# Final linear layer, normalisation and store moved to batch-on-partition layout, with bias and count sums folded into the matmuls

A Trainium2 kernel in raw Bass, reviewed for correctness before it was run.

## The reference

~~~python
import numpy as np
import jax
import jax.numpy as jnp
def _softmax(x, axis=-1):
    return jax.nn.softmax(x, axis=axis)
def _gelu(x):
    return jax.nn.gelu(x, approximate=True)
def _silu(x):
    return jax.nn.silu(x)
def _sigmoid(x):
    return jax.nn.sigmoid(x)
def _layernorm(x, axis=-1, eps=1e-05):
    m = jnp.mean(x, axis=axis, keepdims=True)
    v = jnp.var(x, axis=axis, keepdims=True)
    return (x - m) / jnp.sqrt(v + eps)
def _scatter_add(tgt, idx, src, axis=0):
    return tgt.at[idx].add(src)
def _segment_sum(src, seg, n):
    return jax.ops.segment_sum(src, seg, n)
kernel_name = 'mk_rec_standalone_d1_rec_r8_39cea7'
def setup_inputs(seed: int=0):
    np.random.seed(seed)
    _w = jnp.asarray
    def _rec_inputs():
        import jax
        import jax.numpy as jnp
        _rk = jax.random.key(seed)
        r_rate_idx = jax.random.randint(jax.random.fold_in(_rk, 1), (2048,), 0, 6, jnp.int32)
        r_genre_idx = jax.random.randint(jax.random.fold_in(_rk, 2), (2048, 25), 0, 2, jnp.int32)
        r_director_idx = jax.random.randint(jax.random.fold_in(_rk, 3), (2048, 2186), 0, 2, jnp.int32)
        r_actors_idx = jax.random.randint(jax.random.fold_in(_rk, 4), (2048, 8030), 0, 2, jnp.int32)
        return (r_rate_idx, r_genre_idx, r_director_idx, r_actors_idx)
    r_rate_idx, r_genre_idx, r_director_idx, r_actors_idx = _rec_inputs()
    def _L0_rec_setup():
        import jax, jax.numpy as jnp
        import numpy as np
        NUM_RATE, NUM_GENRE, NUM_DIRECTOR, NUM_ACTOR = (6, 25, 2186, 8030)
        EMB_DIM = 64
        B = 2048
        def _multihot_emb(idx_int, W):
            x = idx_int.astype(jnp.float32)
            emb = jnp.einsum('bv,ev->be', x, W)
            return emb / jnp.sum(x, axis=1, keepdims=True)
        key = jax.random.key(seed)
        ks = jax.random.split(key, 10)
        rate_idx = jax.random.randint(ks[0], (B,), 0, NUM_RATE)
        genre_idx = jax.random.randint(ks[1], (B, NUM_GENRE), 0, 2)
        director_idx = jax.random.randint(ks[2], (B, NUM_DIRECTOR), 0, 2)
        actors_idx = jax.random.randint(ks[3], (B, NUM_ACTOR), 0, 2)
        emb_rate = jax.random.normal(ks[4], (NUM_RATE, EMB_DIM), jnp.float32)
        W_genre = jax.random.normal(ks[5], (EMB_DIM, NUM_GENRE), jnp.float32) / np.sqrt(NUM_GENRE)
        W_director = jax.random.normal(ks[6], (EMB_DIM, NUM_DIRECTOR), jnp.float32) / np.sqrt(NUM_DIRECTOR)
        W_actor = jax.random.normal(ks[7], (EMB_DIM, NUM_ACTOR), jnp.float32) / np.sqrt(NUM_ACTOR)
        W_lin = jax.random.normal(ks[8], (EMB_DIM, 4 * EMB_DIM), jnp.float32) / np.sqrt(4 * EMB_DIM)
        b_lin = jax.random.normal(ks[9], (EMB_DIM,), jnp.float32) * 0.01
        return {'rate_idx': rate_idx, 'genre_idx': genre_idx, 'director_idx': director_idx, 'actors_idx': actors_idx, 'emb_rate': emb_rate, 'W_genre': W_genre, 'W_director': W_director, 'W_actor': W_actor, 'W_lin': W_lin, 'b_lin': b_lin}
    _L0_rec_all = _L0_rec_setup()
    _L0_rec_in = {k: v for k, v in _L0_rec_all.items() if k in ('emb_rate', 'W_genre', 'W_director', 'W_actor', 'W_lin', 'b_lin')}
    del _L0_rec_all
    return {'r_rate_idx': r_rate_idx, 'r_genre_idx': r_genre_idx, 'r_director_idx': r_director_idx, 'r_actors_idx': r_actors_idx, 'L0_rec_emb_rate': _L0_rec_in['emb_rate'], 'L0_rec_W_genre': _L0_rec_in['W_genre'], 'L0_rec_W_director': _L0_rec_in['W_director'], 'L0_rec_W_actor': _L0_rec_in['W_actor'], 'L0_rec_W_lin': _L0_rec_in['W_lin'], 'L0_rec_b_lin': _L0_rec_in['b_lin']}
def reference(r_rate_idx, r_genre_idx, r_director_idx, r_actors_idx, L0_rec_emb_rate, L0_rec_W_genre, L0_rec_W_director, L0_rec_W_actor, L0_rec_W_lin, L0_rec_b_lin):
    import jax
    import jax.numpy as jnp
    def _L0_rec_ref(rate_idx, genre_idx, director_idx, actors_idx, emb_rate, W_genre, W_director, W_actor, W_lin, b_lin):
        import jax, jax.numpy as jnp
        import numpy as np
        NUM_RATE, NUM_GENRE, NUM_DIRECTOR, NUM_ACTOR = (6, 25, 2186, 8030)
        EMB_DIM = 64
        B = 2048
        def _multihot_emb(idx_int, W):
            x = idx_int.astype(jnp.float32)
            emb = jnp.einsum('bv,ev->be', x, W)
            return emb / jnp.sum(x, axis=1, keepdims=True)
        rate_emb = emb_rate[rate_idx]
        genre_emb = _multihot_emb(genre_idx, W_genre)
        director_emb = _multihot_emb(director_idx, W_director)
        actors_emb = _multihot_emb(actors_idx, W_actor)
        feats = jnp.concatenate((rate_emb, genre_emb, director_emb, actors_emb), axis=1)
        return jnp.einsum('bf,ef->be', feats, W_lin) + b_lin
    y = _L0_rec_ref(r_rate_idx, r_genre_idx, r_director_idx, r_actors_idx, L0_rec_emb_rate, L0_rec_W_genre, L0_rec_W_director, L0_rec_W_actor, L0_rec_W_lin, L0_rec_b_lin)
    return y
_drawn_inputs = setup_inputs
def setup_inputs(seed=0):
    import zlib
    import numpy as np
    out = dict(_drawn_inputs(seed))
    spreads = {}
    factors = {'L0_rec_W_director': 64.0, 'L0_rec_W_actor': 200.0}
    for name, (base, spread) in spreads.items():
        noise = np.random.default_rng([zlib.crc32(name.encode()), seed]).standard_normal(out[name].shape)
        drawn = base * np.exp(spread * noise) if base else spread * noise
        out[name] = jnp.asarray(drawn.astype(out[name].dtype))
    for name, factor in factors.items():
        out[name] = (out[name] * factor).astype(out[name].dtype)
    return out
~~~

## The kernel before

This version passed the check below.

~~~python
from contextlib import ExitStack
import concourse.bass as bass
from concourse import mybir
ALU = mybir.AluOpType
ACT = mybir.ActivationFunctionType
AX_X = mybir.AxisListType.X
BF16 = mybir.dt.bfloat16
F32 = mybir.dt.float32
I32 = mybir.dt.int32
U32 = mybir.dt.uint32
P = 128
E = 64
RATES, GENRES, DIRECTORS, ACTORS = 6, 25, 2186, 8030
BATCH = 2048
NQ = 4
COLS = BATCH // NQ
DIR_CHUNKS = DIRECTORS // P
DIR_TAIL = DIRECTORS - DIR_CHUNKS * P
ACT_CHUNKS = ACTORS // P
ACT_TAIL = ACTORS - ACT_CHUNKS * P
GENRE_AT = 96
CHUNKS = DIR_CHUNKS + 1 + ACT_CHUNKS
SLAB = 8
HALF = SLAB // 2
SLABS = CHUNKS // SLAB
SHARED = DIR_CHUNKS
assert CHUNKS % SLAB == 0 and ACT_TAIL <= GENRE_AT and GENRE_AT + GENRES <= P and DIR_CHUNKS == 2 * SLAB + 1
W_GENRE, W_DIRTAIL, W_STREAM = 0, 1, 2
WSLOTS = W_STREAM + CHUNKS
W_FIRST = W_STREAM + DIR_CHUNKS
PIECE = 16
W_PIECES = [(0, 10), (10, W_FIRST)] + [(at, min(at + PIECE, WSLOTS)) for at in range(W_FIRST, WSLOTS, PIECE)]
XRING = 5
BRING = 2
assert SLABS % XRING == 0 and SLABS % BRING == 0
WORDS = HALF * COLS // 2
FORBIDDEN = 0xFFFFFFFF ^ 0x3F803F80
GEN, DIR, ACTR = 0, 1, 2
def rec_head(nc, x_stream, x_dirtail, rate, w_all, emb_rate_t, w_lin_t, bias, out_t):
    with ExitStack() as ctx:
        def sb(name, shape, dt):
            return ctx.enter_context(nc.sbuf_tensor(name, shape, dt))
        def bank(name):
            return ctx.enter_context(nc.psum_tensor(name, [P, COLS], F32))
        def sem(name):
            return ctx.enter_context(nc.semaphore(name))
        x_raw = sb("x_raw", [P, XRING, 2, HALF * COLS], I32)
        x_bf = sb("x_bf", [P, BRING, 2, HALF * COLS], BF16)
        w32 = sb("w32", [P, WSLOTS, E], F32)
        w_parts = sb("w_parts", [P, WSLOTS, 4, E], BF16)
        tail_raw = sb("tail_raw", [DIR_TAIL, COLS], I32)
        tail_bf = sb("tail_bf", [DIR_TAIL, COLS], BF16)
        rate_i = sb("rate_i", [RATES, COLS], I32)
        onehot = sb("onehot", [RATES, COLS], F32)
        rate_wrap = sb("rate_wrap", [RATES, COLS], F32)
        row_no_i = sb("row_no_i", [RATES, 1], I32)
        row_no = sb("row_no", [RATES, 1], F32)
        emb_t = sb("emb_t", [E, RATES], F32)
        lin_rate = sb("lin_rate", [E, E], F32)
        lin_twice = sb("lin_twice", [P, 3, E], F32)
        lin_low = sb("lin_low", [P, 3, E], F32)
        rate_table = sb("rate_table", [RATES, E], F32)
        bias_sb = sb("bias_sb", [E, 1], F32)
        products = sb("products", [P, 2, 2, COLS], F32)
        him = products[:, 0]
        slo = products[:, 1]
        w_rest = products[:, :, :, :].rearrange("p a b n -> p a (b n)").rearrange("p a (s e) -> p a s e", e=E)
        inv = sb("inv", [E, 2, COLS], F32)
        term = sb("term", [E, COLS], F32)
        out_sb = sb("out_sb", [E, COLS], F32)
        seen = sb("seen", [P, 2, WORDS], U32)
        worst = sb("worst", [P, 1], F32)
        ones_f = sb("ones_f", [P, 1], F32)
        wide = sb("wide", [1, 1], I32)
        dir_hm, dir_sl = bank("dir_hm"), bank("dir_sl")
        gen_hm, gen_sl = bank("gen_hm"), bank("gen_sl")
        act_hm, act_sl = bank("act_hm"), bank("act_sl")
        lin0, lin1 = bank("lin0"), bank("lin1")
        landed = [[sem(f"x_landed_{r}_{h}") for h in range(2)] for r in range(XRING)]
        w_landed = [sem(f"w_landed_{i}") for i in range(2)]
        tail_landed, rate_landed, small_landed = sem("tail_landed"), sem("rate_landed"), sem("small_landed")
        conv = [sem("conv_by_vector"), sem("conv_by_scalar")]
        checked = sem("checked")
        used = sem("slabs_used")
        hi_done, rest_done, mid_done, lo_done = sem("hi_done"), sem("rest_done"), sem("mid_done"), sem("lo_done")
        tail_conv, tail_seen = sem("tail_conv"), sem("tail_seen")
        zeroed = sem("zeroed")
        pool_step = sem("pool_step")
        rate_step = sem("rate_step")
        onehot_ready = sem("onehot_ready")
        table_mm, table_ready = sem("table_mm"), sem("table_ready")
        dir_mm, gen_mm = sem("dir_mm"), sem("gen_mm")
        copied = sem("products_copied")
        sums_copied = sem("sums_copied")
        inverted = sem("sums_inverted")
        lin_mm = sem("linear_mm")
        merged = sem("merged")
        term_ready = sem("term_ready")
        out_done, out_free = sem("out_done"), sem("out_free")
        or_step, verdict_mm, verdict = sem("or_step"), sem("verdict_mm"), sem("verdict")
        started = {"pe": [used, dir_mm, lin_mm], "act": [copied], "dve": [checked, tail_seen, inverted, merged], "sp": [out_free]}
        def past(n):
            return n + 1
        block = ctx.enter_context(nc.Block())
        first_cols = W_FIRST * E
        @block.sync
        def _(sp):
            for signal in started["sp"]:
                sp.sem_inc(signal, 1)
            sp.dma_start(w32[:, 0:W_FIRST, :].rearrange("p s e -> p (s e)"), w_all[:, 0:first_cols]).then_inc(w_landed[0], 16)
            sp.dma_start(tail_raw[:, :], x_dirtail[:, 0:COLS]).then_inc(tail_landed, 16)
            sp.dma_start(rate_i[:, :], rate[:, 0:COLS].broadcast_to([RATES, COLS])).then_inc(rate_landed, 16)
            sp.dma_start(w32[:, W_FIRST:, :].rearrange("p s e -> p (s e)"), w_all[:, first_cols:]).then_inc(w_landed[1], 16)
            for r in range(XRING):
                for h in range(2):
                    sp.dma_start(x_raw[:, r, h, :], x_stream[r, h]).then_inc(landed[r][h], 16)
            def refill(q, s):
                for h in range(2):
                    sp.wait_ge(conv[h], q * SLABS + s + 1)
                    sp.dma_start(x_raw[:, s % XRING, h, :],
                                 x_stream[bass.ds(q * SLABS + s + XRING, 1), h].rearrange("s p n -> (s p) n")
                                 ).then_inc(landed[s % XRING][h], 16)
            def store(q):
                sp.wait_ge(merged, past(4 * q + 4))
                sp.dma_start(out_t[:, bass.ds(q * COLS, COLS)], out_sb[:, :]).then_inc(out_done, 16)
                sp.wait_ge(out_done, 16 * q + 16)
                sp.sem_inc(out_free, 1)
            with sp.Fori(0, NQ - 1) as q:
                for s in range(SLABS):
                    refill(q, s)
                store(q)
                sp.wait_ge(tail_conv, q + 1)
                sp.dma_start(tail_raw[:, :], x_dirtail[:, bass.ds((q + 1) * COLS, COLS)]).then_inc(tail_landed, 16)
                sp.wait_ge(onehot_ready, q + 1)
                sp.dma_start(rate_i[:, :], rate[:, bass.ds((q + 1) * COLS, COLS)].broadcast_to([RATES, COLS])
                             ).then_inc(rate_landed, 16)
            for s in range(SLABS - XRING):
                refill(NQ - 1, s)
            store(NQ - 1)
        @block.gpsimd
        def _(pool):
            nc.gpsimd.memset(w_parts[:, :, 2, :], 1.0).then_inc(pool_step, 1)
            pool.wait_ge(pool_step, 1)
            nc.gpsimd.memset(w_parts[GENRE_AT:P, W_STREAM + SHARED, 2, :], 0.0).then_inc(pool_step, 1)
            pool.wait_ge(pool_step, 2)
            for start in range(0, GENRE_AT, 32):
                nc.gpsimd.memset(w_parts[start:start + 32, W_GENRE, 2, :], 0.0).then_inc(pool_step, 1)
                pool.wait_ge(pool_step, 3 + start // 32)
            nc.gpsimd.memset(ones_f[:, :], 1.0).then_inc(pool_step, 1)
            pool.wait_ge(pool_step, 6)
            nc.gpsimd.memset(lin_low[0:E, :, :], 0.0).then_inc(pool_step, 1)
            pool.wait_ge(pool_step, 7)
            nc.gpsimd.iota(row_no_i[:, :], [[0, 1]], base=0, channel_multiplier=1).then_inc(pool_step, 1)
            pool.wait_ge(pool_step, 8)
            nc.gpsimd.tensor_copy(row_no[:, :], row_no_i[:, :]).then_inc(pool_step, 1)
            pool.wait_ge(pool_step, 9)
            for q in range(NQ):
                pool.wait_ge(rate_landed, 16 * q + 16)
                if q >= 1:
                    pool.wait_ge(lin_mm, past(4 * q))
                nc.gpsimd.tensor_copy(onehot[:, :], rate_i[:, :]).then_inc(rate_step, 1)
                pool.wait_ge(rate_step, 4 * q + 1)
                nc.gpsimd.tensor_scalar(rate_wrap[:, :], onehot[:, :], 0.0, float(RATES), ALU.is_lt, ALU.mult).then_inc(rate_step, 1)
                pool.wait_ge(rate_step, 4 * q + 2)
                nc.gpsimd.tensor_tensor(onehot[:, :], onehot[:, :], rate_wrap[:, :], ALU.add).then_inc(rate_step, 1)
                pool.wait_ge(rate_step, 4 * q + 3)
                nc.gpsimd.tensor_scalar(rate_wrap[:, :], onehot[:, :], 0.0, float(RATES - 1), ALU.max, ALU.min).then_inc(rate_step, 1)
                pool.wait_ge(rate_step, 4 * q + 4)
                nc.gpsimd.tensor_scalar(onehot[:, :], rate_wrap[:, :], row_no[:, 0:1], None, ALU.is_equal).then_inc(onehot_ready, 1)
        def group_copy(bank_hm, bank_sl, slot):
            nc.scalar.copy(slo[:, slot, :], bank_sl[:, :]).then_inc(sums_copied, 1)
            nc.scalar.copy(him[:, slot, :], bank_hm[:, :]).then_inc(copied, 1)
        @block.scalar
        def _(act):
            for signal in started["act"]:
                act.sem_inc(signal, 1)
            small = [(emb_t[:, :], emb_rate_t), (lin_rate[:, :], w_lin_t[0:E, :]), (bias_sb[:, :], bias)]
            for g in range(3):
                rows = w_lin_t[(g + 1) * E:(g + 2) * E, :]
                small += [(lin_twice[0:E, g, :], rows), (lin_twice[E:P, g, :], rows), (lin_low[E:P, g, :], rows)]
            for dst, src in small:
                act.dma_start(dst, src).then_inc(small_landed, 16)
            def piece_mid(i):
                lo, hi = W_PIECES[i]
                act.wait_ge(rest_done, i + 1)
                nc.scalar.copy(w_parts[:, lo:hi, 1, :], w_rest[:, i % 2, 0:hi - lo, :]).then_inc(mid_done, 1)
            for i, (lo, hi) in enumerate(W_PIECES):
                act.wait_ge(w_landed[int(lo >= W_FIRST)], 16)
                nc.scalar.copy(w_parts[:, lo:hi, 0, :], w32[:, lo:hi, :]).then_inc(hi_done, 1)
                if i >= 1:
                    piece_mid(i - 1)
            piece_mid(len(W_PIECES) - 1)
            with act.Fori(0, NQ) as q:
                act.wait_ge(tail_landed, 16 * q + 16)
                act.wait_ge(dir_mm, past(q))
                act.wait_ge(tail_seen, past(q))
                nc.scalar.copy(tail_bf[:, :], tail_raw[:, :]).then_inc(tail_conv, 1)
                for s in range(SLABS):
                    act.wait_ge(landed[s % XRING][1], (q * (SLABS // XRING) + s // XRING + 1) * 16)
                    if s >= BRING:
                        act.wait_ge(used, past(q * SLABS + s - BRING + 1))
                        act.wait_ge(checked, past(q * SLABS + s - BRING + 1))
                    else:
                        act.wait_ge(used, past(q * SLABS))
                        act.wait_ge(checked, past(q * SLABS))
                    nc.scalar.copy(x_bf[:, s % BRING, 1, :], x_raw[:, s % XRING, 1, :]).then_inc(conv[1], 1)
                    if s == 4:
                        act.wait_ge(dir_mm, past(q + 1))
                        act.wait_ge(lin_mm, past(4 * q))
                        act.wait_ge(inverted, past(3 * q))
                        group_copy(dir_hm, dir_sl, 0)
                        act.wait_ge(gen_mm, q + 1)
                        group_copy(gen_hm, gen_sl, 1)
                act.wait_ge(used, past((q + 1) * SLABS))
                act.wait_ge(lin_mm, past(4 * q + 2))
                act.wait_ge(inverted, past(3 * q + 1))
                group_copy(act_hm, act_sl, 0)
        @block.vector
        def _(dve):
            for signal in started["dve"]:
                dve.sem_inc(signal, 1)
            nc.vector.memset(seen[:, :, :], 0).then_inc(zeroed, 1)
            def piece_lo(i):
                lo, hi = W_PIECES[i]
                dve.wait_ge(mid_done, i + 1)
                nc.vector.tensor_tensor(w_parts[:, lo:hi, 3, :], w_rest[:, i % 2, 0:hi - lo, :], w_parts[:, lo:hi, 1, :],
                                        ALU.subtract).then_inc(lo_done, 1)
            for i, (lo, hi) in enumerate(W_PIECES):
                dve.wait_ge(hi_done, i + 1)
                if i >= 2:
                    dve.wait_ge(lo_done, i - 1)
                nc.vector.tensor_tensor(w_rest[:, i % 2, 0:hi - lo, :], w32[:, lo:hi, :], w_parts[:, lo:hi, 0, :],
                                        ALU.subtract).then_inc(rest_done, 1)
                if i >= 1:
                    piece_lo(i - 1)
            piece_lo(len(W_PIECES) - 1)
            dve.wait_ge(zeroed, 1)
            dve.wait_ge(table_mm, 1)
            nc.vector.tensor_copy(rate_table[:, :], lin0[0:RATES, 0:E]).then_inc(table_ready, 1)
            def add_term(q, order, bank_lin, slot, group):
                dve.wait_ge(lin_mm, past(4 * q + order + 1))
                dve.wait_ge(inverted, past(3 * q + group))
                nc.vector.tensor_tensor(term[:, :], bank_lin[0:E, :], inv[:, slot, :], ALU.mult).then_inc(term_ready, 1)
                dve.wait_ge(term_ready, 3 * q + group)
                dve.wait_ge(merged, past(4 * q + order))
                nc.vector.tensor_tensor(out_sb[:, :], out_sb[:, :], term[:, :], ALU.add).then_inc(merged, 1)
            with dve.Fori(0, NQ) as q:
                dve.wait_ge(tail_conv, q + 1)
                dve.wait_ge(checked, past(q * SLABS))
                tail_seen_words = seen[0:DIR_TAIL, 0, 0:COLS // 2]
                nc.vector.tensor_tensor(tail_seen_words, tail_seen_words, tail_bf[:, :].bitcast(U32),
                                        ALU.bitwise_or).then_inc(tail_seen, 1)
                dve.wait_ge(tail_seen, past(q + 1))
                for s in range(SLABS):
                    dve.wait_ge(landed[s % XRING][0], (q * (SLABS // XRING) + s // XRING + 1) * 16)
                    if s >= BRING:
                        dve.wait_ge(used, past(q * SLABS + s - BRING + 1))
                    else:
                        dve.wait_ge(used, past(q * SLABS))
                    dve.wait_ge(checked, past(q * SLABS + s))
                    nc.vector.tensor_copy(x_bf[:, s % BRING, 0, :], x_raw[:, s % XRING, 0, :]).then_inc(conv[0], 1)
                    dve.wait_ge(conv[0], q * SLABS + s + 1)
                    nc.vector.tensor_tensor(seen[:, 0, :], seen[:, 0, :], x_bf[:, s % BRING, 0, :].bitcast(U32), ALU.bitwise_or)
                    dve.wait_ge(conv[1], q * SLABS + s + 1)
                    nc.vector.tensor_tensor(seen[:, 1, :], seen[:, 1, :], x_bf[:, s % BRING, 1, :].bitcast(U32),
                                            ALU.bitwise_or).then_inc(checked, 1)
                    if s == 5:
                        dve.wait_ge(sums_copied, 3 * q + 1)
                        dve.wait_ge(merged, past(4 * q))
                        nc.vector.reciprocal(inv[:, 0, :], slo[0:E, 0, :]).then_inc(inverted, 1)
                        dve.wait_ge(sums_copied, 3 * q + 2)
                        nc.vector.reciprocal(inv[:, 1, :], slo[0:E, 1, :]).then_inc(inverted, 1)
                    if s == 6:
                        dve.wait_ge(lin_mm, past(4 * q + 1))
                        dve.wait_ge(small_landed, 16 * 12)
                        dve.wait_ge(out_free, past(q))
                        nc.vector.tensor_scalar(out_sb[:, :], lin1[0:E, :], bias_sb[:, 0:1], None, ALU.add).then_inc(merged, 1)
                        add_term(q, 1, lin0, 0, 1)
                    if s == 7:
                        add_term(q, 2, lin1, 1, 2)
                dve.wait_ge(sums_copied, 3 * q + 3)
                nc.vector.reciprocal(inv[:, 0, :], slo[0:E, 0, :]).then_inc(inverted, 1)
                add_term(q, 3, lin0, 0, 3)
            dve.wait_ge(checked, past(NQ * SLABS))
            nc.vector.tensor_tensor(seen[:, 0, :], seen[:, 0, :], seen[:, 1, :], ALU.bitwise_or).then_inc(or_step, 1)
            dve.wait_ge(or_step, 1)
            nc.vector.tensor_scalar(seen[:, 1, :], seen[:, 0, :], FORBIDDEN, None, ALU.bitwise_and).then_inc(or_step, 1)
            dve.wait_ge(or_step, 2)
            nc.vector.tensor_reduce(worst[:, :], seen[:, 1, :], AX_X, ALU.max).then_inc(or_step, 1)
            dve.wait_ge(verdict_mm, 1)
            nc.vector.tensor_scalar(wide[:, :], lin1[0:1, 0:1], 0.0, None, ALU.is_gt).then_inc(verdict, 1)
        @block.tensor
        def _(pe):
            for signal in started["pe"]:
                pe.sem_inc(signal, 1)
            def group_mm(slot, rhs, bank_hm, bank_sl, start, rows=P):
                nc.tensor.matmul(bank_hm[:, :], w_parts[0:rows, slot, 0:2, :].rearrange("p a e -> p (a e)"), rhs,
                                 start=start, stop=False, skip_group_check=True)
                return nc.tensor.matmul(bank_sl[:, :], w_parts[0:rows, slot, 2:4, :].rearrange("p a e -> p (a e)"), rhs,
                                        start=start, stop=False, skip_group_check=True)
            def chunk(s, j):
                return x_bf[:, bass.ds(s % BRING, 1), j // HALF, (j % HALF) * COLS:(j % HALF + 1) * COLS].rearrange("p s n -> p (s n)")
            def slot_mm(s, j, banks, start=False):
                hm, sl = banks
                w_hm = w_parts[:, bass.ds(s * SLAB + j + W_STREAM, 1), 0:2, :].rearrange("p s a e -> p (s a e)")
                w_sl = w_parts[:, bass.ds(s * SLAB + j + W_STREAM, 1), 2:4, :].rearrange("p s a e -> p (s a e)")
                nc.tensor.matmul(hm[:, :], w_hm, chunk(s, j), start=start, stop=False, skip_group_check=True)
                return nc.tensor.matmul(sl[:, :], w_sl, chunk(s, j), start=start, stop=False, skip_group_check=True)
            def slab_mm(q, s, banks, first=False):
                for j in range(SLAB):
                    if j % HALF == 0:
                        pe.wait_ge(conv[j // HALF], q * SLABS + s + 1)
                    last = slot_mm(s, j, banks, first and j == 0)
                last.then_inc(used, 1)
                return last
            def linear(g, bank_lin, slot):
                nc.tensor.matmul(bank_lin[0:E, :], lin_twice[:, g, :], him[:, slot, :], start=True, stop=False)
                return nc.tensor.matmul(bank_lin[0:E, :], lin_low[:, g, :], slo[:, slot, :], start=False, stop=True)
            pe.wait_ge(small_landed, 16 * 12)
            nc.tensor.matmul(lin0[0:RATES, 0:E], emb_t[:, :], lin_rate[:, :], start=True, stop=True).then_inc(table_mm, 1)
            pe.wait_ge(pool_step, 7)
            pe.wait_ge(lo_done, len(W_PIECES))
            pe.wait_ge(mid_done, len(W_PIECES))
            pe.wait_ge(hi_done, len(W_PIECES))
            pe.wait_ge(table_ready, 1)
            director, actor, genre = (dir_hm, dir_sl), (act_hm, act_sl), (gen_hm, gen_sl)
            with pe.Fori(0, NQ) as q:
                pe.wait_ge(tail_conv, q + 1)
                group_mm(W_DIRTAIL, tail_bf[:, :], *director, True, DIR_TAIL)
                with pe.Fori(0, 2) as s:
                    slab_mm(q, s, director)
                pe.wait_ge(conv[0], q * SLABS + 3)
                slot_mm(2, 0, director).then_inc(dir_mm, 1)
                group_mm(W_GENRE, chunk(2, 1), *genre, True).then_inc(gen_mm, 1)
                pe.wait_ge(copied, past(3 * q))
                slot_mm(2, 1, actor, True)
                for j in range(2, SLAB):
                    if j == HALF:
                        pe.wait_ge(conv[1], q * SLABS + 3)
                    last = slot_mm(2, j, actor)
                last.then_inc(used, 1)
                with pe.Fori(3, 6) as s:
                    slab_mm(q, s, actor)
                pe.wait_ge(merged, past(4 * q))
                pe.wait_ge(onehot_ready, q + 1)
                nc.tensor.matmul(lin1[0:E, :], rate_table[:, :], onehot[:, :],
                                 start=True, stop=True).then_inc(lin_mm, 1)
                pe.wait_ge(copied, past(3 * q + 1))
                linear(DIR, lin0, 0).then_inc(lin_mm, 1)
                slab_mm(q, 6, actor)
                pe.wait_ge(merged, past(4 * q + 1))
                pe.wait_ge(copied, past(3 * q + 2))
                linear(GEN, lin1, 1).then_inc(lin_mm, 1)
                with pe.Fori(7, SLABS) as s:
                    slab_mm(q, s, actor)
                pe.wait_ge(merged, past(4 * q + 2))
                pe.wait_ge(copied, past(3 * q + 3))
                linear(ACTR, lin0, 0).then_inc(lin_mm, 1)
            pe.wait_ge(or_step, 3)
            pe.wait_ge(merged, past(4 * NQ))
            nc.tensor.matmul(lin1[0:1, 0:1], worst[:, :], ones_f[:, :], start=True, stop=True).then_inc(verdict_mm, 1)
def _layout(a, np):
    x = np.zeros((CHUNKS * P, BATCH), a["r_actors_idx"].dtype)
    full_d, full_a = DIR_CHUNKS * P, ACT_CHUNKS * P
    x[0:full_d] = a["r_director_idx"][:, 0:full_d].T
    x[full_d:full_d + ACT_TAIL] = a["r_actors_idx"][:, full_a:].T
    x[full_d + GENRE_AT:full_d + GENRE_AT + GENRES] = a["r_genre_idx"].T
    x[full_d + P:] = a["r_actors_idx"][:, 0:full_a].T
    x = x.reshape(SLABS, 2, HALF, P, NQ, COLS).transpose(4, 0, 1, 3, 2, 5)
    stream = np.ascontiguousarray(x).reshape(NQ * SLABS, 2, P, HALF * COLS)
    w = np.zeros((WSLOTS, P, E), a["L0_rec_W_actor"].dtype)
    w[W_GENRE, GENRE_AT:GENRE_AT + GENRES] = a["L0_rec_W_genre"].T
    w[W_DIRTAIL, 0:DIR_TAIL] = a["L0_rec_W_director"][:, full_d:].T
    w[W_STREAM:W_STREAM + DIR_CHUNKS] = a["L0_rec_W_director"][:, 0:full_d].T.reshape(DIR_CHUNKS, P, E)
    w[W_STREAM + SHARED, 0:ACT_TAIL] = a["L0_rec_W_actor"][:, full_a:].T
    w[W_STREAM + SHARED + 1:] = a["L0_rec_W_actor"][:, 0:full_a].T.reshape(ACT_CHUNKS, P, E)
    return {
        "x_stream": stream,
        "x_dirtail": np.ascontiguousarray(a["r_director_idx"][:, full_d:].T),
        "rate": a["r_rate_idx"].reshape(1, BATCH),
        "w_all": np.ascontiguousarray(w.transpose(1, 0, 2)).reshape(P, WSLOTS * E),
        "emb_rate_t": np.ascontiguousarray(a["L0_rec_emb_rate"].T),
        "w_lin_t": np.ascontiguousarray(a["L0_rec_W_lin"].T),
        "bias": a["L0_rec_b_lin"].reshape(E, 1),
    }
def kernel(**inputs):
    import numpy as np
    import concourse.bacc as bacc
    from concourse.bass_utils import run_bass_kernel_spmd
    laid = _layout({k: np.asarray(v) for k, v in inputs.items()}, np)
    nc = bacc.Bacc("TRN2", target_bir_lowering=False, num_devices=1)
    args = {k: nc.dram_tensor(k, v.shape, mybir.dt.from_np(v.dtype), kind="ExternalInput").ap() for k, v in laid.items()}
    out_t = nc.dram_tensor("out_t", (E, BATCH), F32, kind="ExternalOutput").ap()
    rec_head(nc, out_t=out_t, **args)
    result = run_bass_kernel_spmd(nc, [laid], core_ids=[0])
    return result.results[0]["out_t"].T
~~~

## The change

The closing linear layer now puts 128 batch rows on partitions, so each quarter's four tiles sit side by side in one PSUM bank and the result leaves in natural `[BATCH, E]` order. The multi-hot count comes out of the same matmul as an extra column, through a single 1.0 in `lin_low`, so the reciprocal covers four values per partition and no longer needs the whole sums tile. The bias becomes a seventh row of `rate_table` against a constant row of ones in `onehot`. Waits that only protected the old reciprocals and bias add are removed.

~~~diff
--- before.py
+++ after.py
@@ -13,8 +13,9 @@
 RATES, GENRES, DIRECTORS, ACTORS = 6, 25, 2186, 8030
 BATCH = 2048
 NQ = 4
 COLS = BATCH // NQ
+TILES = COLS // P
 DIR_CHUNKS = DIRECTORS // P
 DIR_TAIL = DIRECTORS - DIR_CHUNKS * P
 ACT_CHUNKS = ACTORS // P
 ACT_TAIL = ACTORS - ACT_CHUNKS * P
@@ -35,9 +36,9 @@
 assert SLABS % XRING == 0 and SLABS % BRING == 0
 WORDS = HALF * COLS // 2
 FORBIDDEN = 0xFFFFFFFF ^ 0x3F803F80
 GEN, DIR, ACTR = 0, 1, 2
-def rec_head(nc, x_stream, x_dirtail, rate, w_all, emb_rate_t, w_lin_t, bias, out_t):
+def rec_head(nc, x_stream, x_dirtail, rate, w_all, emb_rate_t, w_lin_t, bias, out):
     with ExitStack() as ctx:
         def sb(name, shape, dt):
             return ctx.enter_context(nc.sbuf_tensor(name, shape, dt))
         def bank(name):
@@ -50,25 +51,24 @@
         w_parts = sb("w_parts", [P, WSLOTS, 4, E], BF16)
         tail_raw = sb("tail_raw", [DIR_TAIL, COLS], I32)
         tail_bf = sb("tail_bf", [DIR_TAIL, COLS], BF16)
         rate_i = sb("rate_i", [RATES, COLS], I32)
-        onehot = sb("onehot", [RATES, COLS], F32)
+        onehot = sb("onehot", [RATES + 1, COLS], F32)
         rate_wrap = sb("rate_wrap", [RATES, COLS], F32)
         row_no_i = sb("row_no_i", [RATES, 1], I32)
         row_no = sb("row_no", [RATES, 1], F32)
         emb_t = sb("emb_t", [E, RATES], F32)
         lin_rate = sb("lin_rate", [E, E], F32)
         lin_twice = sb("lin_twice", [P, 3, E], F32)
-        lin_low = sb("lin_low", [P, 3, E], F32)
-        rate_table = sb("rate_table", [RATES, E], F32)
-        bias_sb = sb("bias_sb", [E, 1], F32)
+        lin_low = sb("lin_low", [P, 3, E + 1], F32)
+        rate_table = sb("rate_table", [RATES + 1, E], F32)
         products = sb("products", [P, 2, 2, COLS], F32)
         him = products[:, 0]
         slo = products[:, 1]
         w_rest = products[:, :, :, :].rearrange("p a b n -> p a (b n)").rearrange("p a (s e) -> p a s e", e=E)
-        inv = sb("inv", [E, 2, COLS], F32)
-        term = sb("term", [E, COLS], F32)
-        out_sb = sb("out_sb", [E, COLS], F32)
+        inv = sb("inv", [P, TILES, 1], F32)
+        term = sb("term", [P, TILES, E], F32)
+        out_sb = sb("out_sb", [P, TILES, E], F32)
         seen = sb("seen", [P, 2, WORDS], U32)
         worst = sb("worst", [P, 1], F32)
         ones_f = sb("ones_f", [P, 1], F32)
         wide = sb("wide", [1, 1], I32)
@@ -85,21 +85,21 @@
         hi_done, rest_done, mid_done, lo_done = sem("hi_done"), sem("rest_done"), sem("mid_done"), sem("lo_done")
         tail_conv, tail_seen = sem("tail_conv"), sem("tail_seen")
         zeroed = sem("zeroed")
         pool_step = sem("pool_step")
-        rate_step = sem("rate_step")
+        rate_step, lin_low_set = sem("rate_step"), sem("lin_low_set")
         onehot_ready = sem("onehot_ready")
         table_mm, table_ready = sem("table_mm"), sem("table_ready")
         dir_mm, gen_mm = sem("dir_mm"), sem("gen_mm")
         copied = sem("products_copied")
-        sums_copied = sem("sums_copied")
+        first_copied = sem("first_copied")
         inverted = sem("sums_inverted")
         lin_mm = sem("linear_mm")
         merged = sem("merged")
         term_ready = sem("term_ready")
         out_done, out_free = sem("out_done"), sem("out_free")
         or_step, verdict_mm, verdict = sem("or_step"), sem("verdict_mm"), sem("verdict")
-        started = {"pe": [used, dir_mm, lin_mm], "act": [copied], "dve": [checked, tail_seen, inverted, merged], "sp": [out_free]}
+        started = {"pe": [used, dir_mm, lin_mm], "act": [copied], "dve": [checked, tail_seen, merged], "sp": [out_free]}
         def past(n):
             return n + 1
         block = ctx.enter_context(nc.Block())
         first_cols = W_FIRST * E
@@ -121,9 +121,10 @@
                                  x_stream[bass.ds(q * SLABS + s + XRING, 1), h].rearrange("s p n -> (s p) n")
                                  ).then_inc(landed[s % XRING][h], 16)
             def store(q):
                 sp.wait_ge(merged, past(4 * q + 4))
-                sp.dma_start(out_t[:, bass.ds(q * COLS, COLS)], out_sb[:, :]).then_inc(out_done, 16)
+                sp.dma_start(out[bass.ds(q * COLS, COLS), :].rearrange("(t p) e -> p t e", p=P), out_sb[:, :, :]
+                             ).then_inc(out_done, 16)
                 sp.wait_ge(out_done, 16 * q + 16)
                 sp.sem_inc(out_free, 1)
             with sp.Fori(0, NQ - 1) as q:
                 for s in range(SLABS):
@@ -147,38 +148,43 @@
                 nc.gpsimd.memset(w_parts[start:start + 32, W_GENRE, 2, :], 0.0).then_inc(pool_step, 1)
                 pool.wait_ge(pool_step, 3 + start // 32)
             nc.gpsimd.memset(ones_f[:, :], 1.0).then_inc(pool_step, 1)
             pool.wait_ge(pool_step, 6)
-            nc.gpsimd.memset(lin_low[0:E, :, :], 0.0).then_inc(pool_step, 1)
+            nc.gpsimd.memset(onehot[:, :], 1.0).then_inc(pool_step, 1)
             pool.wait_ge(pool_step, 7)
+            nc.gpsimd.memset(lin_low[:, :, :], 0.0).then_inc(pool_step, 1)
+            pool.wait_ge(pool_step, 8)
+            nc.gpsimd.memset(lin_low[0:1, :, E:E + 1], 1.0).then_inc(lin_low_set, 1)
+            pool.wait_ge(lin_low_set, 1)
             nc.gpsimd.iota(row_no_i[:, :], [[0, 1]], base=0, channel_multiplier=1).then_inc(pool_step, 1)
-            pool.wait_ge(pool_step, 8)
+            pool.wait_ge(pool_step, 9)
             nc.gpsimd.tensor_copy(row_no[:, :], row_no_i[:, :]).then_inc(pool_step, 1)
-            pool.wait_ge(pool_step, 9)
+            pool.wait_ge(pool_step, 10)
             for q in range(NQ):
                 pool.wait_ge(rate_landed, 16 * q + 16)
                 if q >= 1:
                     pool.wait_ge(lin_mm, past(4 * q))
-                nc.gpsimd.tensor_copy(onehot[:, :], rate_i[:, :]).then_inc(rate_step, 1)
+                nc.gpsimd.tensor_copy(onehot[0:RATES, :], rate_i[:, :]).then_inc(rate_step, 1)
                 pool.wait_ge(rate_step, 4 * q + 1)
-                nc.gpsimd.tensor_scalar(rate_wrap[:, :], onehot[:, :], 0.0, float(RATES), ALU.is_lt, ALU.mult).then_inc(rate_step, 1)
+                nc.gpsimd.tensor_scalar(rate_wrap[:, :], onehot[0:RATES, :], 0.0, float(RATES), ALU.is_lt, ALU.mult).then_inc(rate_step, 1)
                 pool.wait_ge(rate_step, 4 * q + 2)
-                nc.gpsimd.tensor_tensor(onehot[:, :], onehot[:, :], rate_wrap[:, :], ALU.add).then_inc(rate_step, 1)
+                nc.gpsimd.tensor_tensor(onehot[0:RATES, :], onehot[0:RATES, :], rate_wrap[:, :], ALU.add).then_inc(rate_step, 1)
                 pool.wait_ge(rate_step, 4 * q + 3)
-                nc.gpsimd.tensor_scalar(rate_wrap[:, :], onehot[:, :], 0.0, float(RATES - 1), ALU.max, ALU.min).then_inc(rate_step, 1)
+                nc.gpsimd.tensor_scalar(rate_wrap[:, :], onehot[0:RATES, :], 0.0, float(RATES - 1), ALU.max, ALU.min).then_inc(rate_step, 1)
                 pool.wait_ge(rate_step, 4 * q + 4)
-                nc.gpsimd.tensor_scalar(onehot[:, :], rate_wrap[:, :], row_no[:, 0:1], None, ALU.is_equal).then_inc(onehot_ready, 1)
+                nc.gpsimd.tensor_scalar(onehot[0:RATES, :], rate_wrap[:, :], row_no[:, 0:1], None, ALU.is_equal).then_inc(onehot_ready, 1)
         def group_copy(bank_hm, bank_sl, slot):
-            nc.scalar.copy(slo[:, slot, :], bank_sl[:, :]).then_inc(sums_copied, 1)
+            nc.scalar.copy(slo[:, slot, :], bank_sl[:, :]).then_inc(first_copied, 1)
             nc.scalar.copy(him[:, slot, :], bank_hm[:, :]).then_inc(copied, 1)
         @block.scalar
         def _(act):
             for signal in started["act"]:
                 act.sem_inc(signal, 1)
-            small = [(emb_t[:, :], emb_rate_t), (lin_rate[:, :], w_lin_t[0:E, :]), (bias_sb[:, :], bias)]
+            small = [(emb_t[:, :], emb_rate_t), (lin_rate[:, :], w_lin_t[0:E, :]), (rate_table[RATES:, :], bias)]
             for g in range(3):
                 rows = w_lin_t[(g + 1) * E:(g + 2) * E, :]
-                small += [(lin_twice[0:E, g, :], rows), (lin_twice[E:P, g, :], rows), (lin_low[E:P, g, :], rows)]
+                small += [(lin_twice[0:E, g, :], rows), (lin_twice[E:P, g, :], rows), (lin_low[E:P, g, 0:E], rows)]
+            act.wait_ge(lin_low_set, 1)
             for dst, src in small:
                 act.dma_start(dst, src).then_inc(small_landed, 16)
             def piece_mid(i):
                 lo, hi = W_PIECES[i]
@@ -206,15 +212,13 @@
                     nc.scalar.copy(x_bf[:, s % BRING, 1, :], x_raw[:, s % XRING, 1, :]).then_inc(conv[1], 1)
                     if s == 4:
                         act.wait_ge(dir_mm, past(q + 1))
                         act.wait_ge(lin_mm, past(4 * q))
-                        act.wait_ge(inverted, past(3 * q))
                         group_copy(dir_hm, dir_sl, 0)
                         act.wait_ge(gen_mm, q + 1)
                         group_copy(gen_hm, gen_sl, 1)
                 act.wait_ge(used, past((q + 1) * SLABS))
                 act.wait_ge(lin_mm, past(4 * q + 2))
-                act.wait_ge(inverted, past(3 * q + 1))
                 group_copy(act_hm, act_sl, 0)
         @block.vector
         def _(dve):
             for signal in started["dve"]:
@@ -235,16 +239,19 @@
                     piece_lo(i - 1)
             piece_lo(len(W_PIECES) - 1)
             dve.wait_ge(zeroed, 1)
             dve.wait_ge(table_mm, 1)
-            nc.vector.tensor_copy(rate_table[:, :], lin0[0:RATES, 0:E]).then_inc(table_ready, 1)
-            def add_term(q, order, bank_lin, slot, group):
+            nc.vector.tensor_copy(rate_table[0:RATES, :], lin0[0:RATES, 0:E]).then_inc(table_ready, 1)
+            def add_term(q, order, bank_lin):
+                lin = bank_lin[:, 0:TILES * (E + 1)].rearrange("p (t e) -> p t e", t=TILES)
                 dve.wait_ge(lin_mm, past(4 * q + order + 1))
-                dve.wait_ge(inverted, past(3 * q + group))
-                nc.vector.tensor_tensor(term[:, :], bank_lin[0:E, :], inv[:, slot, :], ALU.mult).then_inc(term_ready, 1)
-                dve.wait_ge(term_ready, 3 * q + group)
+                nc.vector.reciprocal(inv[:, :, :], lin[:, :, E:E + 1]).then_inc(inverted, 1)
+                dve.wait_ge(inverted, 3 * q + order)
+                nc.vector.tensor_tensor(term[:, :, :], lin[:, :, 0:E], inv[:, :, :].broadcast_to([P, TILES, E]),
+                                        ALU.mult).then_inc(term_ready, 1)
+                dve.wait_ge(term_ready, 3 * q + order)
                 dve.wait_ge(merged, past(4 * q + order))
-                nc.vector.tensor_tensor(out_sb[:, :], out_sb[:, :], term[:, :], ALU.add).then_inc(merged, 1)
+                nc.vector.tensor_tensor(out_sb[:, :, :], out_sb[:, :, :], term[:, :, :], ALU.add).then_inc(merged, 1)
             with dve.Fori(0, NQ) as q:
                 dve.wait_ge(tail_conv, q + 1)
                 dve.wait_ge(checked, past(q * SLABS))
                 tail_seen_words = seen[0:DIR_TAIL, 0, 0:COLS // 2]
@@ -263,25 +270,17 @@
                     nc.vector.tensor_tensor(seen[:, 0, :], seen[:, 0, :], x_bf[:, s % BRING, 0, :].bitcast(U32), ALU.bitwise_or)
                     dve.wait_ge(conv[1], q * SLABS + s + 1)
                     nc.vector.tensor_tensor(seen[:, 1, :], seen[:, 1, :], x_bf[:, s % BRING, 1, :].bitcast(U32),
                                             ALU.bitwise_or).then_inc(checked, 1)
-                    if s == 5:
-                        dve.wait_ge(sums_copied, 3 * q + 1)
-                        dve.wait_ge(merged, past(4 * q))
-                        nc.vector.reciprocal(inv[:, 0, :], slo[0:E, 0, :]).then_inc(inverted, 1)
-                        dve.wait_ge(sums_copied, 3 * q + 2)
-                        nc.vector.reciprocal(inv[:, 1, :], slo[0:E, 1, :]).then_inc(inverted, 1)
                     if s == 6:
                         dve.wait_ge(lin_mm, past(4 * q + 1))
-                        dve.wait_ge(small_landed, 16 * 12)
                         dve.wait_ge(out_free, past(q))
-                        nc.vector.tensor_scalar(out_sb[:, :], lin1[0:E, :], bias_sb[:, 0:1], None, ALU.add).then_inc(merged, 1)
-                        add_term(q, 1, lin0, 0, 1)
+                        rate_term = lin1[:, 0:TILES * (E + 1)].rearrange("p (t e) -> p t e", t=TILES)[:, :, 0:E]
+                        nc.vector.tensor_copy(out_sb[:, :, :], rate_term).then_inc(merged, 1)
+                        add_term(q, 1, lin0)
                     if s == 7:
-                        add_term(q, 2, lin1, 1, 2)
-                dve.wait_ge(sums_copied, 3 * q + 3)
-                nc.vector.reciprocal(inv[:, 0, :], slo[0:E, 0, :]).then_inc(inverted, 1)
-                add_term(q, 3, lin0, 0, 3)
+                        add_term(q, 2, lin1)
+                add_term(q, 3, lin0)
             dve.wait_ge(checked, past(NQ * SLABS))
             nc.vector.tensor_tensor(seen[:, 0, :], seen[:, 0, :], seen[:, 1, :], ALU.bitwise_or).then_inc(or_step, 1)
             dve.wait_ge(or_step, 1)
             nc.vector.tensor_scalar(seen[:, 1, :], seen[:, 0, :], FORBIDDEN, None, ALU.bitwise_and).then_inc(or_step, 1)
@@ -313,13 +312,19 @@
                     last = slot_mm(s, j, banks, first and j == 0)
                 last.then_inc(used, 1)
                 return last
             def linear(g, bank_lin, slot):
-                nc.tensor.matmul(bank_lin[0:E, :], lin_twice[:, g, :], him[:, slot, :], start=True, stop=False)
-                return nc.tensor.matmul(bank_lin[0:E, :], lin_low[:, g, :], slo[:, slot, :], start=False, stop=True)
+                for t in range(TILES):
+                    at = t * (E + 1)
+                    cols = slice(t * P, (t + 1) * P)
+                    nc.tensor.matmul(bank_lin[:, at:at + E + 1], slo[:, slot, cols], lin_low[:, g, :],
+                                     start=True, stop=False, skip_group_check=True)
+                    last = nc.tensor.matmul(bank_lin[:, at:at + E], him[:, slot, cols], lin_twice[:, g, :],
+                                            start=False, stop=True, skip_group_check=True)
+                last.then_inc(lin_mm, 1)
             pe.wait_ge(small_landed, 16 * 12)
             nc.tensor.matmul(lin0[0:RATES, 0:E], emb_t[:, :], lin_rate[:, :], start=True, stop=True).then_inc(table_mm, 1)
-            pe.wait_ge(pool_step, 7)
+            pe.wait_ge(pool_step, 8)
             pe.wait_ge(lo_done, len(W_PIECES))
             pe.wait_ge(mid_done, len(W_PIECES))
             pe.wait_ge(hi_done, len(W_PIECES))
             pe.wait_ge(table_ready, 1)
@@ -342,21 +347,23 @@
                 with pe.Fori(3, 6) as s:
                     slab_mm(q, s, actor)
                 pe.wait_ge(merged, past(4 * q))
                 pe.wait_ge(onehot_ready, q + 1)
-                nc.tensor.matmul(lin1[0:E, :], rate_table[:, :], onehot[:, :],
-                                 start=True, stop=True).then_inc(lin_mm, 1)
+                for t in range(TILES):
+                    last = nc.tensor.matmul(lin1[:, t * (E + 1):t * (E + 1) + E], onehot[:, t * P:(t + 1) * P],
+                                            rate_table[:, :], start=True, stop=True)
+                last.then_inc(lin_mm, 1)
                 pe.wait_ge(copied, past(3 * q + 1))
-                linear(DIR, lin0, 0).then_inc(lin_mm, 1)
+                linear(DIR, lin0, 0)
                 slab_mm(q, 6, actor)
                 pe.wait_ge(merged, past(4 * q + 1))
                 pe.wait_ge(copied, past(3 * q + 2))
-                linear(GEN, lin1, 1).then_inc(lin_mm, 1)
+                linear(GEN, lin1, 1)
                 with pe.Fori(7, SLABS) as s:
                     slab_mm(q, s, actor)
                 pe.wait_ge(merged, past(4 * q + 2))
                 pe.wait_ge(copied, past(3 * q + 3))
-                linear(ACTR, lin0, 0).then_inc(lin_mm, 1)
+                linear(ACTR, lin0, 0)
             pe.wait_ge(or_step, 3)
             pe.wait_ge(merged, past(4 * NQ))
             nc.tensor.matmul(lin1[0:1, 0:1], worst[:, :], ones_f[:, :], start=True, stop=True).then_inc(verdict_mm, 1)
 def _layout(a, np):
@@ -380,17 +387,17 @@
         "rate": a["r_rate_idx"].reshape(1, BATCH),
         "w_all": np.ascontiguousarray(w.transpose(1, 0, 2)).reshape(P, WSLOTS * E),
         "emb_rate_t": np.ascontiguousarray(a["L0_rec_emb_rate"].T),
         "w_lin_t": np.ascontiguousarray(a["L0_rec_W_lin"].T),
-        "bias": a["L0_rec_b_lin"].reshape(E, 1),
+        "bias": a["L0_rec_b_lin"].reshape(1, E),
     }
 def kernel(**inputs):
     import numpy as np
     import concourse.bacc as bacc
     from concourse.bass_utils import run_bass_kernel_spmd
     laid = _layout({k: np.asarray(v) for k, v in inputs.items()}, np)
     nc = bacc.Bacc("TRN2", target_bir_lowering=False, num_devices=1)
     args = {k: nc.dram_tensor(k, v.shape, mybir.dt.from_np(v.dtype), kind="ExternalInput").ap() for k, v in laid.items()}
-    out_t = nc.dram_tensor("out_t", (E, BATCH), F32, kind="ExternalOutput").ap()
-    rec_head(nc, out_t=out_t, **args)
+    out = nc.dram_tensor("out", (BATCH, E), F32, kind="ExternalOutput").ap()
+    rec_head(nc, out=out, **args)
     result = run_bass_kernel_spmd(nc, [laid], core_ids=[0])
-    return result.results[0]["out_t"].T
+    return result.results[0]["out"]
~~~

## The check

The check is the build for the chip, then a run in the instruction-level simulator with its race detector on. The run must end, and the outputs must be finite and agree with the reference within bounds. The ways it can end:

A. it passes
B. a data race: two accesses to the same memory (SBUF, PSUM or DRAM) that nothing orders, a PSUM bank conflict among them
C. a semaphore race: a wait that different increments can meet, or an increment or clear that is not ordered with a wait and can change what the wait sees
D. deadlock or hang: instructions wait on each other for ever, whether the build finds the cycle, the simulator stops, or the run times out
E. NaN or inf turns up in an output or on the way
F. wrong values: finite, but they differ from the reference by more than the check allows
G. a read of memory that was never written or still holds another tile's data, or an access out of bounds
H. the build refuses the kernel: no space, an operand or instruction that the hardware rules do not allow, or a check of the builder such as low-precision accumulation
I. the chip stops the program with an error

## The review, before the run

**PSUM accumulation in `linear`, the least trusted place.** Four tiles share one bank at columns 65t to 65t+64.
- The `slo` matmul has `start=True` over 65 columns. Per the Trainium skill's "PSUM — Partial Sum Buffer" page, this clears the written bits of the whole bank but leaves the data.
- It sets the bits of its own 65 columns, and the `him` matmul with `start=False` then adds onto 64 of them.
- The next tile's start clears bits of tiles that are already complete, so nothing is lost. With the reverse order or interleaved tiles it would be.
- The group that starts 65 wide stops 64 wide under `skip_group_check=True`. The rate matmuls on `lin1` do not skip the check. The older bank groups never stop and are read anyway, so skipped groups should not trip it. Some doubt remains.

**Count column.** `slo` rows 0..63 hold the sums and rows 64..127 the low products. `lin_low` is zeroed whole, `[0:1, :, E:E+1]` is 1.0, and the DMA fills `[E:P, g, 0:E]`. Column E is therefore the sum exactly once, and columns 0..63 take only the low part. Every element of `lin_low` is written.

**`lin_low` ordering.** Pool waits `pool_step` 8 before the 1.0 memset, which raises `lin_low_set`. The scalar engine waits on that before its DMAs. PE waits `small_landed` at 16*12, and the list holds 3 + 9 = 12 DMAs. Pool waits on nothing from the scalar engine before that point, so no cycle arises.

**`pool_step`.** The increments are 1, 2, 3–5, 6 (`ones_f`), 7 (`onehot`), 8 (`lin_low`), 9 (iota) and 10 (`row_no`). All waits match, and PE's wait of 8 covers `w_parts`, `onehot` and `lin_low`.

**Bias row.** `onehot[6]` keeps the memset 1.0, because every later Pool operation writes `[0:RATES]`. `rate_table[RATES:, :]` comes by DMA and rows 0..5 from the vector engine, on disjoint partitions. PE waits `small_landed` and `table_ready`.

**`lin_mm`.** There is one start plus four increments per quarter, each on the last tile's matmul. Callers no longer chain a second increment.

**`inverted` and `term_ready`.** `inverted` is no longer pre-incremented, and its wait is now `3 * q + order` for orders 1 to 3. Both semaphores gain three per trip. Waiting on `term_ready` protects `inv` before the next reciprocal. The next `inverted` wait follows the previous add, which protects `term`.

**Banks `lin0` and `lin1`.**
- GEN overwrites the rate result only after `merged` past(4q+1), the copy to `out_sb`.
- ACTR overwrites DIR after past(4q+2), the first add.
- The next quarter's rate matmul waits past(4(q+1)), after all adds.
- The vector engine reads only after all four tiles, so no bank is shared in time.

**Removed waits.** The vector engine no longer reads `slo`. Reuse of slot 0 is guarded by `lin_mm` past(4q) and past(4q+2), which cover its only reader, PE. For the alias with `w_rest`, `lo_done` reaches the scalar engine through PE and `dir_mm`. `first_copied` is never waited on; PE still relies on `copied` from the later scalar copy, as before.

**Progress.** Rate and DIR need slabs up to 5 and the scalar copy at s == 4. The vector engine blocks only after converting slab 6. No new cycle.

**Output.** `"(t p) e -> p t e"` maps row q*512 + t*128 + p to tile t, partition p, which matches `cols`. `out_free` protects `out_sb` against the store.

**Operands.** The multiply has one PSUM input and one stride-0 SBUF input. The matmul shapes are 128×128 by 128×65, 128×128 by 128×64 and 7×128 by 7×64. The rate copy skips the unwritten column E. Nothing exceeds a bank, and SBUF use shrinks.

**Numerics.** The products and reciprocal are the same as before, with the operand roles swapped.

Chances: A 86%, B 3%, C 1%, D 1%, E 1%, F 2%, G 2%, H 3%, I 1%.
Forecast: A

## The result

The version passed the check.

## Why

**Four tiles in one bank.** Tile t uses columns 65t to 65t+64, so the last column is 259 of 512.

In `linear`, each tile issues its `slo` matmul with `start=True` over 65 columns. The `him` matmul with `start=False` follows at once over the first 64. The Trainium skill's "PSUM — Partial Sum Buffer" page says a start clears the written bits of the whole bank but keeps the data. When tile t+1 starts, tile t already has both parts, so only bits of finished results are lost.

Had the loop issued the four `him` matmuls first, each with a start, and then the four `slo` matmuls without one, the bits of tiles 0 to 2 would be clear again. Their `slo` results would overwrite the high and middle parts (not run).

**The count.** `slo` rows 0..63 hold the sums. `lin_low` is zeroed whole, one row gets 1.0 by `memset(lin_low[0:1, :, E:E + 1], 1.0)`, and the DMA writes only `lin_low[E:P, g, 0:E]`. Column 64 is therefore one copy of the sum. A 1.0 over rows 0..63 would multiply it by 64 (not run).

**Memset against DMA on `lin_low`.** Pool waits `pool_step` 8 before the 1.0 memset, which raises `lin_low_set`. The scalar engine runs `act.wait_ge(lin_low_set, 1)` before its DMAs. PE waits for 16*12 on `small_landed`, and the list has 3 + 9 = 12 entries. That chain also covers the 1.0, which PE's own wait of 8 on `pool_step` does not reach. Without the scalar wait, the whole-tile memset and the DMAs would write the same rows unordered (not run).

**Counts.** `linear` increments `lin_mm` itself, on the last tile only, and the callers dropped their `.then_inc(lin_mm, 1)`. The total stays at four per quarter. `inverted` left the `started` list, and its wait changed to plain `3 * q + order`. Keeping the early increment with that wait would have let the multiply run before its reciprocal finished (not run).

**Bank reuse.** The rate result in `lin1` is copied to `out_sb` before GEN, which waits `merged` past(4q+1). DIR in `lin0` is consumed before ACTR, which waits past(4q+2). The next quarter waits past(4(q+1)). Each add follows a wait on its multiply's `term_ready`, so `merged` also means that the PSUM read has ended.

**Dropped waits on `inverted`.** In the quarter loop the vector engine no longer reads `slo`. There only PE does, and the remaining `lin_mm` waits, past(4q) and past(4q+2), cover it before slot 0 is written again.

**Uninitialised column.** In the first quarter, column 64 of each tile in `lin1` is unwritten when the rate term is read. The slice `[:, :, 0:E]` skips it.

**Bias.** `onehot` row 6 keeps its 1.0 because later Pool operations write `[0:RATES]` only.

The evidence is one pass, with no run that leaves a part out. It does not show whether each `skip_group_check=True` is needed, or how close the numbers come to the bounds.

## On a chip

A simulator pass leaves open the hardware's own rounding in the fp32 matmuls and the reciprocal; nothing shown covers those. PE still takes `copied`, raised by the second of two scalar copies, as proof that the `slo` copy before it has landed. By the code this rests on the order within one engine, and no chip run is shown.

## The review in hindsight

The forecast was right. The deciding step was following the written bits tile by tile: "The next tile's start clears bits of tiles that are already complete, so nothing is lost." Recounting `lin_mm`, `inverted` and `pool_step` closed other likely failures, and the note that the rate copy skips column E closed the uninitialised read.

One statement is too broad: "With the reverse order or interleaved tiles it would be." Reversing the two matmuls within a tile, with the start on `him`, would lose nothing by the rule on the PSUM page. The 64 shared columns would add, and column 64, whose bit is clear, would be overwritten with the count. The dangerous orders are another tile's start between the two matmuls of one tile, and a start left on the second of the two.

"PE's wait of 8 covers `w_parts`, `onehot` and `lin_low`" is also loose. The 1.0 is written after step 8, and it reaches PE through `lin_low_set` and `small_landed`. The review traced that chain in its earlier paragraph on `lin_low` ordering, so the conclusion stands.

## What to carry to other kernels

When several accumulation groups share a PSUM bank, finish every matmul of one group before the next group's start, because on trn2 a start clears the written bits of the whole bank on the quadrants it writes. When a helper takes over a semaphore increment or an early increment is dropped, recount each wait on that semaphore over all trips. When padding columns are added, check that every read of the tile skips them until something has written them.
